# A change to a kernel

A Trainium2 kernel in Tile. Each change is traced through the code before it is run; then its result is given, and at the end why.

## The inputs

From the reference program:

~~~python
kernel_name = 'mk_pixart_seq_d1_seqx_r4_8f379d'
~~~

The reference program's inputs, by name, type and shape:

~~~text
x: float32 [8, 512, 256]
cond_1024: float32 [8, 256]
ctx_1024: float32 [8, 64, 256]
L0_xcond_ln_gamma: float32 [256]
L0_xcond_ln_beta: float32 [256]
L0_xcond_Wq: float32 [256, 256]
L0_xcond_Wk: float32 [256, 256]
L0_xcond_Wv: float32 [256, 256]
L0_xcond_router_W: float32 [768, 3]
L0_xcond_router_b: float32 [3]
L0_xcond_e_w1: float32 [3, 768, 512]
L0_xcond_e_b1: float32 [3, 512]
L0_xcond_e_w2: float32 [3, 512, 256]
L0_xcond_e_b2: float32 [3, 256]
L0_xcond_gate_w1: float32 [768, 256]
L0_xcond_gate_b1: float32 [256]
L0_xcond_gate_w2: float32 [256, 256]
L0_xcond_gate_b2: float32 [256]
L0_xcond_out_w: float32 [256, 256]
L0_xcond_out_b: float32 [256]
~~~

## The kernel

This version passes the check below. Parts that the changes do not touch are left out, as marked.

~~~python
from contextlib import ExitStack
import concourse.bass as bass
import concourse.tile as tile
from concourse import mybir
from concourse.masks import make_identity
from concourse._compat import with_exitstack
F32 = mybir.dt.float32
AF = mybir.ActivationFunctionType
ALU = mybir.AluOpType
AX = mybir.AxisListType
PSUM = bass.MemoryType.PSUM
@with_exitstack
# ... lines 13 to 36 left out
):
    nc = tc.nc
    P = 128
    B, T, H = x.shape
    CT = context.shape[1]
    E, C3, RH = e_w1.shape
    KH = H // P
    NT = T // P
    RC = RH // P
    NE = E * RC
# ... lines 47 to 49 left out
    ED = E - 1
# ... lines 51 to 53 left out
    const = ctx.enter_context(tc.tile_pool(name="const", bufs=1))
    dram = ctx.enter_context(tc.tile_pool(name="dram", bufs=2, space=bass.MemoryType.DRAM))
    setup = ctx.enter_context(tc.tile_pool(name="setup", bufs=2))
    xpool = ctx.enter_context(tc.tile_pool(name="xpool", bufs=2))
    npool = ctx.enter_context(tc.tile_pool(name="npool", bufs=2))
    work = ctx.enter_context(tc.tile_pool(name="work", bufs=2))
    hpool = ctx.enter_context(tc.tile_pool(name="hpool", bufs=1))
    psum = ctx.enter_context(tc.tile_pool(name="psum", bufs=1, space=PSUM))
    spare = []
    bank_of = {}
    def bank(i, name):
        ps = psum.tile([P, 512], F32, tag=f"b{i}", name=name)
        bank_of[ps.name] = i
        return ps
    def spares(*banks):
        spare[:] = banks
    def misc(name):
        spare.append(spare.pop(0))
        return bank(spare[-1], name)
# ... lines 73 to 82 left out
    TB = 32
    NH = T // 2
    NJ = NH // TB
# ... lines 86 to 92 left out
    def load_x(b):
        x_sb[b] = xpool.tile([P, NT, H], F32, tag="x", name=f"x_{b}")
        j, a = b // 2, b % 2
        if j == 0:
            rows = x[b].rearrange("(t p) d -> p t d", p=P)
# ... lines 98 to 102 left out
    def load_x_blocks(b):
        S["xb", b] = xpool.tile([P, KH, T], F32, tag="xb", name=f"xb_{b}")
# ... lines 105 to 109 left out
    NX = B * CT // P
# ... lines 111 to 125 left out
    rows = scr[:, P : 2 * P]
# ... lines 127 to 162 left out
    w1 = const.tile([P, 2 * KH, R0 + ED], F32, tag="w1", name="w1")
# ... lines 164 to 174 left out
        (a11, a12), (a21, a22) = a
# ... lines 176 to 205 left out
    vT = const.tile([P, KH, B * CT], F32, tag="vT", name="vT")
# ... lines 207 to 223 left out
    def wake(n):
        if not ps_wake:
            ps_wake.append(misc("ps_wake"))
# ... lines 227 to 229 left out
    def small_transposes():
        pt = either("pt_rows")
        nc.tensor.transpose(pt[:, :P], rows, ident)
        nc.vector.tensor_copy(cols, pt[:, :NR])
        nc.gpsimd.tensor_copy(b2T[:, :, :E], b2_c.rearrange("p e k -> p k e"))
        nc.vector.tensor_copy(
            condT[:, :, :B], pt[:, NR : NR + KH * B].rearrange("p (b k) -> p k b", k=KH)
        )
    def context_transposes(d):
        pt = either(f"pt_ctx_{d}").rearrange("p (k b t q) -> p k b t q", k=KH, b=B, t=NX // 2)
        for k in range(KH):
            for t in range(NX // 2):
                nc.tensor.transpose(
                    pt[:, k, :, t, :], ctx_sb[:, d * (NX // 2) + t, k : H : KH], ident
                )
        dst = ctxT.rearrange("p k (b h c) -> p (k b) h c", b=B, h=2)[:, :, d, :]
        src = pt.rearrange("p k b t q -> p (k b) (t q)")
        (nc.scalar.copy if d else nc.vector.tensor_copy)(dst, src)
    def transpose_weights(dst, w_sb, name, evacuate, in_order=False):
        pt = either(f"pt_{name}")
        for k in range(KH):
            for i in range(KH):
                nc.tensor.transpose(
                    pt[:, k * H + i * P : k * H + (i + 1) * P], w_sb[:, i, k * P : (k + 1) * P], ident
                )
        if in_order:
            dst = dst.rearrange("p k (q i) -> p k i q", i=KH)
            pt = pt.rearrange("p (k i q) -> p k i q", k=KH, i=KH)
        else:
            dst = dst.rearrange("p k n -> p (k n)")
        evacuate(dst, pt)
    def project(w_sb, src, evacuate, name, ms=range(KH), parts=1):
        def part(t, h):
            return t.rearrange("p (b h c) -> p b h c", b=B, h=parts)[:, :, h, :]
# ... lines 264 to 272 left out
    def keep_v(m, ps):
        nc.scalar.copy(vT[:, m, :], ps)
    def join_keys():
        ps = either("ps_kq").rearrange("p (m n) -> p m n", n=H)
# ... lines 277 to 282 left out
        nc.scalar.copy(wkqT, ps)
    def keep_m(m, ps):
        ps = ps.rearrange("p (b c) -> p b c", c=CT)
        first = m0[:, m * B : (m + 1) * B]
        nc.scalar.copy(first, ps[:, :, 0])
        nc.vector.tensor_tensor(
            mr[:, m, :, 1:], ps[:, :, 1:], first.unsqueeze(2).to_broadcast([P, B, CT - 1]), ALU.subtract
        )
    rbias = const.tile([P, NP, ED], F32, tag="rbias", name="rbias")
    def row_half(i):
        return slice(i * CT, (i + 1) * CT)
    rbd = dram.tile([2, NP, ED], F32, tag="rbd", name="rbd")
    def router_anchor():
        ps = either("ps_rb")
        for k in range(KH):
            nc.tensor.matmul(
                ps[:ED, :B], rwd[:, 2 * KH + k, :], condT[:, k, :B], start=(k == 0), stop=False
            )
        for k in range(KH):
            nc.tensor.matmul(
                ps[:ED, :B], rw2[:, k, :ED], beta_c[:, k : k + 1].to_broadcast([P, B]),
                start=False, stop=(k == KH - 1),
            )
        dst = rrow.rearrange("e (i j) -> e j i", i=2)
        src = ps[:ED, :B].rearrange("e (j i) -> e j i", i=2)
        nc.scalar.activation(dst, src, AF.Identity, bias=rb_c[:, 0:1])
    def store_router_anchor():
        nc.gpsimd.dma_start(rbd.rearrange("i j e -> e (i j)"), rrow)
    def load_router_column():
        nc.gpsimd.dma_start(
            rw_all.rearrange("p d e -> p (d e)"),
            router_W[:H, :].rearrange("d e -> (d e)").partition_broadcast(P),
        )
        nc.gpsimd.dma_start(gamma_all, ln_gamma.partition_broadcast(P))
    def router_column():
        nc.gpsimd.tensor_tensor(gg, rw_all[:, :, ED], rw_all[:, :, 0], ALU.subtract)
        nc.gpsimd.tensor_tensor(gg, gg, gamma_all, ALU.mult)
    def spread_router_bias():
        for i in range(2):
            nc.gpsimd.dma_start(
                rbias[row_half(i), :, :].rearrange("p j e -> p (j e)"),
                rbd[i].rearrange("j e -> (j e)").partition_broadcast(CT),
            )
    def store_router_rows(j):
        S["vrd", j] = dram.tile([2, ED, CT], F32, tag="vrd", name=f"vrd_{j}")
        for i in range(2):
            nc.gpsimd.dma_start(
                S["vrd", j][i].rearrange("e c -> c e"), S["vw", j][row_half(i), R0:]
            )
    def spread_router_rows(j):
        vrd = S.pop(("vrd", j))
        S["vr", j] = work.tile([P, ED, 2, TB], F32, tag="vr", name=f"vr_{j}", bufs=1)
        for i in range(2):
            nc.gpsimd.dma_start(
                S["vr", j][row_half(i), :, :, :].rearrange("p e g c -> p (e g c)"),
                vrd[i].rearrange("e c -> (e c)").partition_broadcast(CT),
            )
    abias = const.tile([P, NCH, B], F32, tag="abias", name="abias")
    ar = {}
    def anchor_rows(g):
        n = RC if g < E else KH
        ps = (either if g == E else misc)(f"ps_ar_{g}")[:, : n * QB]
# ... lines 345 to 353 left out
    def anchor_columns(g):
        n = RC if g < E else KH
        cs = slice(g * RC, g * RC + n)
        nc.vector.tensor_tensor(
            abias[:, cs, :],
            ar[g].rearrange("p (c b) -> p c b", b=QB)[:, :, :B],
            b1_c[:, cs].unsqueeze(2).to_broadcast([P, n, B]),
            ALU.add,
        )
    w2o = const.tile([P, NE, H], F32, tag="w2o", name="w2o")
    w2s = const.tile([P, 3, NE // 2, P], F32, tag="w2s", name="w2s")
# ... lines 365 to 367 left out
    ow_sb = const.tile([P, KH, H], F32, tag="ow_sb", name="ow_sb")
    gw2_sb = const.tile([P, KH, H], F32, tag="gw2_sb", name="gw2_sb")
    gw2s = const.tile([P, 3, P], F32, tag="gw2s", name="gw2s")
    w2 = {}
    def load_blocks(dst, src):
        for k in range(dst.shape[1]):
            for i in range(P // TB):
                lo = k * P + i * TB
                nc.sync.dma_start(
                    dst[i * TB : (i + 1) * TB, k, :].rearrange("r (j c) -> r j c", c=TB),
                    src[:, lo : lo + TB].rearrange("(j r) c -> r j c", r=TB),
                )
    def late_scratch():
        scr = scratch(1, 1, "scr_wa")
        wa[1], wa[2] = by_k(scr[:, :HK], RH), by_k(scr[:, HK:], RH)
        scr = scratch(0, 2, "scr_w2")
        w2[0], w2[1] = by_k(scr[:, :HK], RH), by_k(scr[:, HK:], RH)
        scr = scratch(1, 2, "scr_w2T")
        w2[2], w2["T"] = by_k(scr[:, :HK], RH), by_k(scr[:, HK:], RH)
    def load_second(e):
        load_blocks(w2[e], e_w2[e])
    def transpose_second(e):
        for k in range(KH):
            nc.vector.transpose(w2["T"][:, k, :], w2[e][:, k, :])
    def second_layer(e):
        w2T = w2["T"]
        for i in range(0, RC, 2):
            ps = misc(f"ps_w2o_{e}_{i}")
            for d in range(2):
                for k in range(KH):
                    nc.tensor.matmul(
                        ps[:, d * H : (d + 1) * H], w2T[:, k, (i + d) * P : (i + d + 1) * P], ow_sb[:, k, :],
# ... lines 400 to 402 left out
            nc.scalar.copy(w2o[:, c : c + 2, :].rearrange("p c n -> p (c n)"), ps)
# ... lines 404 to 410 left out
    def second_bias():
        ps = misc("ps_b2o")[:, : KH * QB]
# ... lines 413 to 422 left out
        for i in range(KH):
            nc.vector.tensor_scalar(
                b2o[:, i, 1:], b2o[:, i, 1:], b2o[:, i, 0:1], None, ALU.subtract
            )
        nc.vector.tensor_tensor(b2o[:, :, 0], b2o[:, :, 0], ob_c, ALU.add)
    S = {}
# ... lines 429 to 432 left out
    def statistics(b, t0, t1):
        j, i = b // 2, b % 2
        if b % 2 == 0 and t0 == 0:
            S["mv", j] = work.tile([P, 2, NT, nc.vector.BN_AGGR_DIM], F32, tag="mv", name=f"mv_{j}")
        for t in range(t0, t1):
            st = work.tile([P, nc.vector.BN_STATS_DIM], F32, tag="st", name=f"st_{b}_{t}")
# ... lines 439 to 441 left out
    def deviation(b):
        aggregate()
        j, i = b // 2, b % 2
        S["sd", b] = work.tile([P, NT], F32, tag="sd", name=f"sd_{b}")
        nc.scalar.activation(S["sd", b], S["mv", j][:, i, :, 1], AF.Sqrt, bias=eps_t)
    def normalize(b, t0=0, t1=NT):
        mv = S["mv", b // 2][:, b % 2]
        if t0 == 0:
            S["rstd", b] = work.tile([P, NT], F32, tag="rstd", name=f"rstd_{b}")
# ... lines 451 to 453 left out
        for t in range(t0, t1):
            nc.vector.tensor_scalar(
                xn[:, t, :], x_sb[b][:, t, :], mv[:, t, 0:1], rstd[:, t : t + 1], ALU.subtract, ALU.mult
            )
        S["xn", b] = xn
    def scale_x(dst, k, src, vector):
        if vector:
            nc.vector.tensor_scalar(
                dst, src, gamma_c[:, k : k + 1], beta_c[:, k : k + 1], ALU.mult, ALU.add
            )
        else:
            nc.scalar.activation(
                dst, src, AF.Identity, bias=beta_c[:, k : k + 1], scale=gamma_c[:, k : k + 1]
            )
    def transpose_x(b, banks):
        S["nxT", b] = npool.tile([P, KH, T], F32, tag="nxT", name=f"nxT_{b}")
        for k in range(KH):
            pt = banks[k](f"pt_x_{b}_{k}")
            for t in range(NT):
# ... lines 473 to 476 left out
    def logits(j):
        if ("lg", j) not in S:
            S["lg", j] = work.tile([P, E, NJ], F32, tag="lg", name=f"lg_{j}")
            nc.gpsimd.memset(S["lg", j][:, 0, :], 0.0)
        return S["lg", j]
    def router_part(b, t0=0, t1=NT):
        j, a = b // 2, b % 2
        lg = logits(j)
        junk = work.tile([P, H], F32, tag="pv", name=f"junk_{b}", bufs=1)
        sums = lg[:, 2, a * NT : (a + 1) * NT]
        if j == 0:
            sums = work.tile([P, NT], F32, tag="ls", name=f"ls_{b}")
        for t in range(t0, t1):
# ... lines 490 to 492 left out
        if j == 0:
            for h in range(2):
                for q in range(NT):
                    nc.gpsimd.tensor_copy(
                        lg[side(a, h), 2, q::NT], sums[q * TB : (q + 1) * TB, 2 * h : 2 * h + 2]
                    )
    def store_x(b):
        j, a = b // 2, b % 2
        if a == 0:
            S["xd", j] = dram.tile([2, T, H], F32, tag="xd", name=f"xd_{j}")
        for i, h in SIDES:
            nc.sync.dma_start(tile_rows(S["xd", j][i], a, h), S["xn", b][side(i, h), :, :])
    def regroup_x(b):
        xg = work.tile([P, KH, T], F32, tag="xg", name=f"xg_{b}", bufs=1)
        load_blocks(xg, S["xd", b // 2][b % 2])
        S["xg", b] = xg
    def transpose_blocks(b):
        xg = S.pop(("xg", b))
        nxT = npool.tile([P, KH, T], F32, tag="nxT", name=f"nxT_{b}")
# ... lines 512 to 515 left out
    def combine_x(j, engine, ts=range(4)):
        b11, b21, b12, b22 = (S["nxT", 2 * j + i][:, k, :] for i in range(2) for k in range(KH))
        if 0 in ts:
            S["T", j] = work.tile([P, 3, T], F32, tag="T", name=f"T_{j}", bufs=1)
        t1, t2, t4 = (S["T", j][:, i, :] for i in range(3))
        t3 = b12
        for i, (dst, p, q) in enumerate(((t1, b12, b11), (t2, b22, t1), (t3, b22, b12), (t4, b21, t2))):
            if i in ts:
                engine.tensor_tensor(dst, p, q, ALU.subtract)
    def scores(j):
        ps = misc(f"ps_s_{j}")
# ... lines 527 to 536 left out
        w = work.tile([P, 2, NJ, TB], F32, tag="w", name=f"w_{j}", bufs=1)
# ... lines 538 to 542 left out
        mx = work.tile([P, NJ], F32, tag="mx", name=f"mx_{j}")
        nc.vector.tensor_reduce(mx, tokens, AX.XY, ALU.max)
        sm = work.tile([P, NJ], F32, tag="sm", name=f"sm_{j}")
        S["sm", j] = sm
        if j == 0:
            nc.vector.tensor_tensor(w, w, by_token(mx), ALU.subtract)
            nc.scalar.activation(w, w, AF.Exp, scale=SCALE)
            return
        nmx = work.tile([P, NJ], F32, tag="nmx", name=f"nmx_{j}")
# ... lines 552 to 557 left out
    def sum_weights(j):
        nc.vector.tensor_reduce(
            S["sm", j], S["w", j].rearrange("p g j c -> p j g c"), AX.XY, ALU.add
        )
    def by_token(a):
        return a.unsqueeze(1).unsqueeze(3).to_broadcast([P, 2, NJ, TB])
    def softmax(j):
        w, sm = S["w", j], S.pop(("sm", j))
        rs = work.tile([P, NJ], F32, tag="rs", name=f"rs_{j}")
        nc.vector.reciprocal(rs, sm)
        nc.vector.tensor_tensor(w, w, by_token(rs), ALU.mult)
    def turn_weights(j):
        wT, w = work.tile([P, T], F32, tag="wT", name=f"wT_{j}", bufs=1), S["w", j]
        S["wT", j] = wT
        nc.vector.transpose(wT, w.rearrange("p g j c -> p (g j c)"))
        for i, h in SIDES:
            nc.vector.transpose(
                wT[side(i, 1 - h), h * NH : (h + 1) * NH],
                w[side(i, h), 1 - h, :, :].rearrange("p j c -> p (j c)"),
            )
    def router_logits(j):
        w, lg, vr = S["w", j], S["lg", j], S["vr", j]
        le = work.tile([P, ED, NJ], F32, tag="le", name=f"le_{j}")
        for e in range(ED):
            pv = work.tile([P, 2, NJ, TB], F32, tag="pv", name=f"pv_{j}_{e}", bufs=1)
            nc.vector.tensor_tensor(
                pv, w, vr[:, e, :, :].unsqueeze(2).to_broadcast([P, 2, NJ, TB]), ALU.mult
            )
            nc.vector.tensor_reduce(
                le[:, e, :], pv.rearrange("p g j c -> p j g c"), AX.XY, ALU.add
            )
        nc.vector.tensor_tensor(
            lg[:, 1:, :], lg[:, 1:, :], rbias[:, j, :].unsqueeze(2).to_broadcast([P, ED, NJ]), ALU.add
        )
        nc.vector.tensor_tensor(lg[:, 1:, :], le, lg[:, 1:, :], ALU.add)
        mx = work.tile([P, NJ], F32, tag="rmx", name=f"rmx_{j}")
        nc.vector.tensor_reduce(mx, lg.rearrange("p e j -> p j e"), AX.X, ALU.max)
        nc.vector.tensor_tensor(
            lg, lg, mx.unsqueeze(1).to_broadcast([P, E, NJ]), ALU.subtract
        )
    def router_exp(j):
        S["ex", j] = work.tile([P, E, NJ], F32, tag="ex", name=f"ex_{j}")
# ... lines 600 to 602 left out
    def router(j):
        ex = S.pop(("ex", j))
        sm = work.tile([P, NJ], F32, tag="rsm", name=f"rsm_{j}")
        nc.vector.tensor_reduce(sm, ex.rearrange("p e j -> p j e"), AX.X, ALU.add)
        rs = work.tile([P, NJ], F32, tag="rrs", name=f"rrs_{j}")
        nc.vector.reciprocal(rs, sm)
        nc.vector.tensor_tensor(
            pr[:, : E * NJ].rearrange("p (e j) -> p e j", j=NJ),
            ex, rs.unsqueeze(1).to_broadcast([P, E, NJ]), ALU.mult,
        )
    def spread_probabilities(j):
        n = E * NJ
        prT = work.tile([P, TB], F32, tag="prT", name=f"prT_{j}", bufs=1)
        nc.vector.transpose(prT, pr)
        pd = dram.tile([len(SIDES), E * NH], F32, tag="pd", name=f"pd_{j}")
        for q, (i, h) in enumerate(SIDES):
# ... lines 619 to 621 left out
        S["pb", j] = work.tile([P, 2, 2, E, NH], F32, tag="pb", name=f"pb_{j}", bufs=1)
# ... lines 623 to 627 left out
    def value_weights(j, g, copy=nc.scalar.copy, whole=True):
        if ("vw", j) not in S:
            S["vw", j] = work.tile([P, R0 + ED], F32, tag="vw", name=f"vw_{j}", bufs=1)
        n0, n1 = (g * RH, (g + 1) * RH) if g < E else (G0, R0 + ED)
        vw = S["vw", j][:, n0:n1]
        ps = misc(f"ps_vw_{j}_{g}")[:, : n1 - n0]
        for k in range(KH):
            nc.tensor.matmul(
                ps,
                vT[:, k, j * 2 * CT : (j + 1) * 2 * CT],
                w1[:, KH + k, n0:n1],
                start=(k == 0),
                stop=(k == KH - 1),
            )
# ... lines 642 to 651 stand in the diff
    U, Z, Y = {}, {}, {}
    last_half, finished = {}, {}
    def product(ps, lhsT, rhs, start=False):
        return nc.tensor.matmul(ps, lhsT, rhs, start=start, stop=True, skip_group_check=not start)
    def half_product(ps, lhsT, rhs, half, start=False):
        prior_half, prior = last_half.get(ps.name, (half, None))
        if prior_half == half or start:
            ins = product(ps, lhsT, rhs, start)
        else:
            tag = bank_of[ps.name]
            if tag not in finished:
                finished[tag] = [tc.alloc_semaphore(f"half_{tag}"), 0]
            finished[tag][1] += 1
            prior.then_inc(finished[tag][0])
            group = f"half_{tag}_{finished[tag][1]}"
            tc.add_to_no_dep_group(group, prior.ins)
            tc.no_tile_sem_insts.add(prior.ins.name)
            nc.tensor.wait_ge(*finished[tag])
            ins = product(ps, lhsT, rhs, start)
            tc.declare_fence(ins.ins, group=group)
        last_half[ps.name] = half, ins
    def read_bank(ps):
        last_half.pop(ps.name, None)
    def fresh(j, e):
        for n, y, z in zip(PAIRS[e], (4, 6), Z_BANKS[e]):
            Y[n], Z[n] = bank(y, f"ps_y_{j}_{n}"), bank(z, f"ps_z_{j}_{n}")
    def evidence(j, groups, W=None):
        todo = []
        for n, new in groups:
            c = 2 * GROUPS[n]
            for i, ps in ((0, Y[n] if new else U[n]), (1, Z[n])):
                todo.append((ps, i, c + (i if new else 1 - i), new))
        if W is not None:
            c = 2 * GROUPS[0]
            todo[:0] = [(Y[0], 0, c, False), (Z[0], 1, c, False)]
# ... lines 687 to 693 stand in the diff
        c = 2 * GROUPS[n] + d
        return S["h", i, c // RC][:, c % RC, :]
    def silu(j, n, i, d, src=None):
        c = 2 * GROUPS[n] + d
        h = chunk(n, i, d)
        nc.scalar.activation(
            h, h if src is None else src, AF.Silu, bias=abias[:, c, 2 * j + i : 2 * j + i + 1]
        )
    def add(n, i, d, part):
        h = chunk(n, i, d)
        nc.vector.tensor_tensor(h, h, part, ALU.add)
    def keep_part(n, i, d, part):
        nc.scalar.copy(chunk(n, i, d), part)
    def hidden(j, q, k, i):
        return S["h", i, 2 * q // RC][:, (2 * q + k) % RC, :]
    def nx_operands(j, n, which):
        q = GROUPS[n]
        c = 2 * q
        A, Bx, T_ = S["nxT", 2 * j], S["nxT", 2 * j + 1], S["T", j]
        def a(k, d):
            return w1[:, k, (c + d) * P : (c + d + 1) * P]
        dst, lhsT, rhs = {
            1: (U, a(0, 0), A[:, 0, :]),
            2: (Y, a(1, 0), A[:, 1, :]),
# ... lines 718 to 723 left out
        return dst[n], lhsT, rhs
    def nx_product(j, n, which, start=False):
        product(*nx_operands(j, n, which), start=start)
# ... lines 727 to 735 left out
    def weigh_chunk(j, m, i, d):
        q = GROUPS[m]
        if d is None:
            b12 = hidden(j, q, 0, 1)
            nc.vector.tensor_tensor(b12, b12, hidden(j, q, 0, 0), ALU.subtract)
# ... lines 741 to 743 left out
    def gate_layer(j, steps):
        n = 0
        for i in range(2):
            for k in range(KH):
                S["hg", i, k] = hpool.tile([P, T], F32, tag=f"hg{i}{k}", name=f"hg_{2 * j + i}_{k}")
        U[n], Z[n], Y[n] = (bank(i, f"ps_{u}_{j}_{n}") for i, u in ((0, "u"), (2, "z"), (3, "y")))
# ... lines 750 to 754 left out
        spares(7, 5)
        nx_product(j, n, 5, True)
        keep_part(n, 1, 1, Z[n])
        for step in steps.get("gate first", ()):
# ... lines 759 to 762 left out
        for step in steps.get("gate early", ()):
            step()
        nx_product(j, n, 3)
        for step in steps.get("gate", ()):
            step()
        nx_product(j, n, 7)
        add(n, 1, 1, U[n])
        for step in steps.get("gate end", ()):
# ... lines 771 to 773 left out
        W = bank(1, f"ps_w_{j}")
        fresh(j, 0)
        evidence(j, [(m, True) for m in PAIRS[0]], W=W)
        add(n, 0, 0, Y[n])
        add(n, 1, 0, Z[n])
        add(n, 1, 1, W)
        silu(j, n, 0, 0)
    def finish_groups(j, groups):
        for n in groups:
            silu(j, n, 0, 1, U[n])
            if n:
                add(n, 1, 0, Z[n])
# ... lines 786 to 788 left out
    def expert_layer(j, e, steps):
        a, b = PAIRS[e]
        def run(point):
            for step in steps.get((e, point), ()):
                step()
        if e:
            finish_groups(j, PAIRS[e - 1])
        run("S")
        for i in range(2):
            S["h", i, e] = h_tile(i, e, f"h_{2 * j + i}_{e}")
        U[a] = bank(3, f"ps_u_{j}_{a}")
# ... lines 800 to 803 left out
        U[b] = bank(1, f"ps_u_{j}_{b}")
# ... lines 805 to 811 left out
        if e > 1 or e and j:
            weigh(j, 4)
            run("W")
            weigh(j, 1)
        spares(*Z_BANKS[1 - e % 2])
        nx_product(j, a, 2)
        add(a, 0, 0, Y[a])
        nx_product(j, a, 5)
        keep_part(a, 1, 1, Z[a])
        run("A")
# ... lines 822 to 827 left out
        add(b, 0, 0, Y[b])
# ... lines 829 to 831 left out
        spares(*Z_BANKS[1 - e % 2], 4, 6)
        run("B")
        for n in (a, b):
            nx_product(j, n, 7)
            add(n, 1, 1, U[n])
        for n in (a, b):
            weigh_early(n)
        run("C")
        if e:
            weigh(j, 6 if j or e > 1 else 10)
        for n in (a, b):
            silu(j, n, 1, 1)
            weigh_rest(n)
        for n in (a, b):
            nx_product(j, n, 3)
        run("D")
        for n in (a, b):
            nx_product(j, n, 4)
        if e + 1 < E:
            fresh(j, e + 1)
# ... lines 852 to 857 stand in the diff
        "P1.1 Z.1 | w11.0 s00.0 s11.0",
        "P4.0 Z.2 | st0.0",
        "U.0 P1.1 | st0.1 st0.2",
        "P5.2 Z.0 | k00.1 st0.3",
        "P1.2 P4.0 | k11.2 a10.0",
        "P2.3 P5.1 | st1.0 s10.0 st1.1 s01.0",
        "Y.2 P1.2 | st1.2",
        "P2.1 V.2 | st1.3 k00.2 g0 dev",
        "P6.1 P2.2 | g1",
        "P1.3 P3.2 | a00.2",
        "P6.2 P6.1 | g2 g3",
        "P3.2 P1.3 | k10.1 nm0.0",
        "Y.1 P5.3 | nm0.1 k00.3 nm0.2",
        "P5.1 Z.3 | nm0.3 xd0 s00.2 nm1.0 nm1.1",
        "Y.3 P6.2 | k11.1 nm1.2 nm1.3 xd1 xb0 xg xb1",
        "P7.1 P2.1 | w00.2 k10.2 lg0.0",
        "P5.3 P2.3 | a10.2",
        "P6.3 P7.1 | a00.1 s10.2 a00.3 k11.3",
        "P7.2 V.1 | a11.1 s00.1",
        "P1.4 P6.3 | w10.2 s00.3 w00.1",
        "Y.4 P7.2 | s11.1 w00.3 k10.3",
        "P1.6 P1.4 | a11.2",
        "U.1 P3.3 | w11.1 s11.2 lg0.1 k00.4",
        "P4.1 V.3 | w11.2",
        "U.2 P1.6 | lg0.2 lg0.3",
        "P4.2 P4.1 | lg1.0 k00.6 lg1.1",
        "P6.4 P3.1 | s01.1 lg1.2 lg1.3",
        "P7.3 P4.2 | w01.1",
        "P3.1 P6.4 | df.2 s01.2",
        "P6.6 P7.3 | w01.2 k10.4 a10.1",
        "P3.3 P5.6 | a11.3 s10.1",
        "P1.5 P6.6 | a10.3 s11.3 w10.1",
        "P7.4 Z.6 | s10.3 w11.3 k10.6",
        "P2.4 P1.5 | w10.3",
        "P4.3 P5.5 | df.1 k00.5 df.3",
        "U.3 P2.4 |",
        "P5.6 Z.5 | a00.4",
        "P6.5 P4.3 | s00.4 k11.6 w00.4",
        "P7.6 Z.4 | s01.3",
        "P5.5 P6.5 | w01.3",
        "P2.5 P7.6 | k10.5 k11.5",
        "Y.5 P3.6 | a11.6",
        "Y.6 P7.4 | s11.6 w11.6",
        "P7.5 P5.4 |",
        "P4.6 V.5 |",
        "P5.4 P7.5 |",
        "U.6 P3.5 | k11.4 a11.5",
        "P2.6 V.6 | a11.4 s11.5 s11.4 w11.5",
        "P3.5 P2.5 | w11.4",
        "P4.5 V.4 | a10.5",
        "U.5 P2.6 | a00.5 s10.5 s00.5",
        "U.4 P3.4 | w10.5 a00.6",
        "P4.4 P4.5 | w00.5 s00.6",
        "P3.6 P4.6 | df.5 s01.5 w00.6",
        "P3.4 P4.4 | s01.6 a10.6",
# ... lines 913 to 923 left out
    def half_layers(j):
        W = {}
        banks_of = {"U": U, "V": Z, "Y": Y, "Z": Z, "W": W}
        def target(kind, n):
            role = kind[0] if kind[0] != "P" else nx_role(kind)
            dst = banks_of[role]
            key = f"{'Z' if role == 'V' else role}.{n}"
            fresh_ = (n or role == "W") and (j, key) not in opened
            if fresh_:
                opened.add((j, key))
                dst[n] = bank(HOME[key], f"ps_{key[0].lower()}_{j}_{n}")
            return dst, fresh_
        def nx_role(kind):
            return {"2": "Y", "3": "Z", "5": "Z"}.get(kind[1], "U")
        def half(token, k):
            kind, n = token.split(".")
            n = int(n)
            dst, start = target(kind, n)
            rows = row_half(k)
            if kind[0] == "P":
                ps, lhsT, rhs = nx_operands(j, n, int(kind[1]))
                half_product(ps, lhsT[rows, :], rhs[rows, :], k, start)
# ... lines 946 to 952 stand in the diff
            "vw": lambda: value_differences(j, 1),
            "r": lambda: (router(j), spread_probabilities(j)),
            "xb0": lambda: load_x_blocks(2 * j),
            "xb1": lambda: load_x_blocks(2 * j + 1),
            **{f"g{n}": lambda n=n: gate_differences(j, (n,)) for n in range(4)},
        }
        ahead = {
            "dev": lambda: [deviation(b0 + i) for i in range(2)],
            "xd0": lambda: store_x(b0),
            "xd1": lambda: store_x(b0 + 1),
            "xg": lambda: regroup_x(b0),
        }
        by_tile = {"st": statistics, "nm": normalize, "lg": router_part}
        def step(token):
# ... lines 967 to 969 left out
            if token in ahead or token[:2] in by_tile:
                if j + 1 == NP:
                    return
                if token in ahead:
                    ahead[token]()
                    return
                i, t = int(token[2]), int(token[4])
                by_tile[token[:2]](b0 + i, t, t + 1)
# ... lines 978 to 988 left out
            elif kind == "w11" and not n:
                add(n, 1, 1, W[0])
                read_bank(W[0])
            elif kind[0] == "w":
                weigh_chunk(j, n, i, d)
            elif kind[0] == "a":
                part = {(0, 0): Y, (1, 1): U, (1, 0): Z}[i, d][n]
                add(n, i, d, part)
                read_bank(part)
            elif kind == "s01":
# ... lines 999 to 1006 left out
        for slot in SLOTS:
            products, steps = slot.split("|")
            for k, token in enumerate(products.split()):
                half(token, k)
# ... lines 1011 to 1014 left out
    def gate_differences(j, steps=range(4)):
        (b11, b12), (b21, b22) = [[S["hg", i, k] for i in range(2)] for k in range(2)]
        if 0 in steps:
            gate_sums[j] = [
                work.tile([P, T], F32, tag=tag, name=f"g_{name}_{j}", bufs=n)
                for name, tag, n in (("t2", "r21", 1), ("t3", "yb", 2), ("t4", "yb", 2))
            ]
        t2, t3, t4 = gate_sums[j]
        todo = ((b12, b12, b11), (t2, b22, b12), (t3, t2, b11), (t4, b21, t2))
        for n in steps:
            dst, p, m = todo[n]
            nc.vector.tensor_tensor(dst, p, m, ALU.subtract)
    def outputs(j, steps):
        last = j == NP - 1
        def run(point):
            for step in steps.get(point, ()):
                step()
# ... lines 1032 to 1034 left out
        def scratch_x(tag):
            return work.tile([P, T], F32, tag=tag, name=f"g_{tag}_{j}", bufs=1)
        def gate(k, i, src, part=None):
            if part is not None:
                nc.vector.tensor_tensor(hg[k][i], src, part, ALU.add)
                src = hg[k][i]
            nc.scalar.activation(hg[k][i], src, AF.Sigmoid, bias=gb2_c[:, k : k + 1])
        t2, t3, t4 = gate_sums.pop(j)
        g1, g2, g22 = scratch_x("r11"), scratch_x("r12"), scratch_x("r22")
        u, z, y = (bank(i, f"ps_g{n}_{j}") for n, i in (("u", 0), ("z", 2), ("y", 4)))
        product(u, gw[0][0], b11, start=True)
        product(z, gw2s[:, S1, :], b12, start=True)
# ... lines 1047 to 1050 left out
        nc.scalar.copy(g1, u)
        nc.scalar.copy(g22, z)
        spares(6, 7, 4)
        product(y, gw[0][1], b21, start=True)
        product(u, gw2s[:, S2, :], t2)
        nc.scalar.copy(g2, u)
        finish_silu()
        gate(0, 0, g1, y)
        product(z, gw2s[:, S4, :], b22)
        gate(0, 1, g2, z)
        product(u, gw[1][0], t3)
        gate(1, 1, g22, u)
        run("begin")
        weigh_last()
        run("gate")
        NQ = NE // 2
# ... lines 1067 to 1074 stand in the diff
        def subtract(dst, other):
            (k, i), (k2, i2), (k3, i3) = dst, *other
            for e in range(E):
                d, p, m = (
                    S["h", ii, e].rearrange("p (q k) t -> p q k t", k=2)[:, :, kk, :]
                    for kk, ii in ((k, i), (k2, i2), (k3, i3))
                )
                nc.vector.tensor_tensor(d, p, m, ALU.subtract)
        def bias_sum(role, i, row):
            r = work.tile([P, T], F32, tag=role, name=f"{role}_{j}", bufs=1)
            nc.scalar.activation(
                by_side(r), pb[:, row, :, 1, :], AF.Identity, bias=b2o[:, i, 0:1],
                scale=b2o[:, i, 1:2],
            )
            for e in range(2, E):
                nc.vector.scalar_tensor_tensor(
                    by_side(r), pb[:, row, :, e, :], b2o[:, i, e : e + 1], by_side(r), ALU.mult, ALU.add
                )
            return r
        def keep(r, ps):
            nc.vector.tensor_tensor(r, r, ps, ALU.add)
        def store(yb, i, row, ts, queues):
            rows_out = out[2 * j + row, ts, :].rearrange("(j r) c -> r j c", r=TB)
            for m in range(P // TB):
                lo = i * P + m * TB
                queues[m % len(queues)].dma_start(
                    rows_out[:, :, lo : lo + TB],
                    yb[m * TB : (m + 1) * TB, ts].rearrange("r (j c) -> r j c", c=TB),
                )
        def finish(r, ps, i, row):
            yb = work.tile([P, T], F32, tag="yb", name=f"yb_{2 * j + row}_{i}")
            nc.vector.tensor_tensor(r, r, ps, ALU.add)
            nc.vector.tensor_tensor(r, r, S["hg", row, i], ALU.mult)
            nc.vector.transpose(yb, r)
            nc.gpsimd.tensor_tensor(yb, yb, S["xb", 2 * j + row][:, i, :], ALU.add)
            store(yb, i, row, slice(0, T), (nc.sync,))
        def finish_early(r, i, row):
            xb = S["xb", 2 * j + row][:, i, :]
            yb = work.tile([P, T], F32, tag="yb", name=f"yb_{2 * j + row}_{i}")
            nc.vector.transpose(yb, xb)
            nc.vector.tensor_tensor(r, r, S["hg", row, i], ALU.mult)
            nc.vector.tensor_tensor(r, r, yb, ALU.add)
# ... lines 1117 to 1120 left out
        def finish_late(r, ps, i, row):
            g = gated(ps, i, row, slice(0, T))
            nc.vector.tensor_tensor(r, r, g, ALU.add)
            nc.vector.transpose(g, r)
            store(g, i, row, slice(0, T), (nc.sync,))
        r11, r22, r12, r21 = (
            bias_sum(f"r{i + 1}{row + 1}", i, row) for i, row in ((0, 0), (1, 1), (0, 1), (1, 0))
        )
        ug = u
        u, y, z = (bank(i, f"ps_{n}2_{j}") for i, n in ((1, "u"), (3, "y"), (5, "z")))
        experts(u, lambda q: a(q, 0, 0), 0, 0, start=True)
        product(ug, gw[1][1], t4)
        gate(1, 0, ug)
        keep(r11, u)
        run("P1")
        experts(z, combo(S1), 0, 1, start=True)
        subtract((0, 1), ((1, 1), (0, 1)))
        keep(r22, z)
        subtract((0, 0), ((0, 1), (0, 0)))
        run("P5")
        experts(u, combo(S2), 0, 1)
# ... lines 1142 to 1148 stand in the diff
            experts(u, lambda q: a(q, 1, 0), 0, 0)
            finish(r22, u, 1, 1)
            run("P7")
            experts(z, combo(S4), 1, 1)
            finish(r12, z, 0, 1)
            run("P3")
            experts(u, lambda q: a(q, 1, 1), 0, 1)
            finish(r21, u, 1, 0)
            run("P4")
            return
        def turn_rest(r):
            rest = work.tile([P, 2, NT, P], F32, tag="xg", name="rest", bufs=1)
            for n, part in enumerate((S["hg", 0, 0], r)):
                pt = misc(f"pt_rest_{n}")
                for t in range(NT):
                    ts = slice(t * P, (t + 1) * P)
                    nc.tensor.transpose(pt[:, ts], part[:, ts], ident)
                nc.scalar.copy(rest[:, n, :, :].rearrange("p t c -> p (t c)"), pt)
            return rest
        def token_experts(ps, t):
            for q in range(NQ):
                product(ps, hidden(j, q, 1, 0)[:, t * P : (t + 1) * P], a(q, 0, 1), start=q == 0)
        def finish_rows(y, rest, ps, t, queue):
            nc.vector.tensor_tensor(y, ps, rest[:, 0, t, :], ALU.mult)
            nc.vector.tensor_tensor(y, y, rest[:, 1, t, :], ALU.add)
            queue.dma_start(out[2 * j, t * P : (t + 1) * P, :P], y)
        subtract((0, 1), ((1, 0), (0, 1)))
        experts(z, combo(S4), 1, 1)
        finish_early(r11, 0, 0)
        finish_early(r21, 1, 0)
        finish(r12, z, 0, 1)
        experts(u, lambda q: a(q, 1, 0), 0, 0)
        finish(r22, u, 1, 1)
        rest = turn_rest(r11)
        experts(u, lambda q: a(q, 1, 1), 0, 1)
        tokens = [bank(b, f"ps_tokens_{b}")[:, :P] for b in (2, 0, 5, 3)]
        for t in range(NT):
            token_experts(tokens[t], t)
        finish_late(r21, u, 1, 0)
        y = work.tile([P, NT, P], F32, tag="yb", name="y_rows")
        for t in range(NT):
            finish_rows(y[:, t, :], rest, tokens[t], t, nc.sync if t % 2 else nc.scalar)
    with tc.manual_schedule(engines=None):
# ... lines 1192 to 1196 left out
        for d in range(2):
            half = slice(d * NX // 2, (d + 1) * NX // 2)
            nc.sync.dma_start(ctx_sb[:, half, :], ctx_rows[:, half, :])
        nc.sync.dma_start(wv_sb, pairs_of(Wv))
        load_table(AF.Sqrt)
        load_x(0)
        load_x(1)
# ... lines 1204 to 1210 left out
        transpose_weights(wqT, wq_sb, "wq", nc.scalar.copy, True)
# ... lines 1212 to 1215 left out
        statistics(0, 0, NT)
# ... lines 1217 to 1219 left out
        statistics(1, 0, NT)
# ... lines 1221 to 1226 left out
        transpose_x(0, (misc, misc))
        load_router_column()
        value_weights(0, E)
        transpose_x(1, (misc, either))
# ... lines 1231 to 1236 left out
        combine_x(0, nc.vector, (0, 1))
        scores(0)
        anchor_rows(0)
        combine_x(0, nc.gpsimd, (2,))
        router_column()
        spread_router_bias()
        combine_weights(0)
        spread_router_rows(0)
        sum_weights(0)
        softmax(0)
        turn_weights(0)
        late_scratch()
        load_anchor(1)
        load_anchor(2)
        nc.sync.dma_start(ow_sb, rows_of(out_w))
        nc.sync.dma_start(gw2_sb, rows_of(gate_w2))
        load_second(0)
        for j in range(NP):
            within, between = {}, {}
            def put(where, n, step, *args):
                where.setdefault(n, []).append(lambda: step(*args))
            if j == 0:
                put(within, "gate first", value_weights, 0, 0, nc.scalar.copy, False)
                put(within, "gate early", value_differences, 0, 0)
                put(within, "gate early", value_weights, 0, 1, nc.scalar.copy, False)
                put(within, "gate", load_table, AF.Silu)
                put(within, (0, "S"), combine_x, 0, nc.vector, (3,))
                put(within, (0, "S"), value_differences, 0, 1)
                put(within, (0, "S"), router_part, 0)
                put(within, (0, "A"), router_part, 1)
                put(within, (0, "A"), load_x, 2)
                put(within, (0, "A"), load_x, 3)
                put(within, (0, "B"), combine_weights, 1)
                put(within, (0, "B"), combine_weights, 2)
                put(within, (0, "B"), combine_gate)
                put(within, (0, "A"), router_logits, 0)
                put(within, (0, "A"), load_second, 1)
                put(within, (0, "C"), transpose_second, 0)
                put(within, (0, "C"), value_weights, 0, 2)
                put(within, (0, "C"), anchor_rows, 1)
                put(within, (0, "C"), anchor_columns, 1)
                put(within, (0, "C"), anchor_rows, 2)
                put(within, (0, "C"), second_bias)
                put(within, (0, "C"), router_exp, 0)
                put(within, (0, "D"), router, 0)
                put(within, (0, "C"), load_second, 2)
                put(within, (0, "D"), second_layer, 0)
                put(within, (0, "D"), spread_probabilities, 0)
                put(within, (0, "D"), combine_second, 0)
                put(within, (1, "A"), transpose_second, 1)
                put(within, (1, "B"), second_layer, 1)
                put(within, (1, "B"), combine_second, 1)
                put(within, (1, "C"), transpose_second, 2)
# ... lines 1290 to 1306 stand in the diff
                    for b in (b0, b1):
                        put(within, (1, "S"), deviation, b)
                    for b in (b0, b1):
                        put(within, (1, "S"), normalize, b)
                        put(within, (1, "S"), store_x, b)
                    put(within, (1, "C"), regroup_x, b0)
                    put(within, (1, "B"), router_part, b0)
                    put(within, (1, "B"), router_part, b1)
                put(between, "begin", transpose_blocks, b0)
                put(between, "gate", regroup_x, b1)
                put(between, "begin", value_weights, j + 1, E)
# ... lines 1318 to 1331 stand in the diff
            else:
                for e in range(E):
                    expert_layer(j, e, within)
            outputs(j, between)
_INS = ["x", "cond_1024", "ctx_1024"] + [
    "L0_xcond_" + n
    for n in (
        "ln_gamma", "ln_beta", "Wq", "Wk", "Wv", "router_W", "router_b", "e_w1", "e_b1", "e_w2",
        "e_b2", "gate_w1", "gate_b1", "gate_w2", "gate_b2", "out_w", "out_b",
    )
]
_OUTS = [((8, 512, 256), "float32")]
def kernel(**inputs):
    import numpy as _np
    import concourse.bacc as _bacc
# ... lines 1347 to 1355 left out
    for i, (shape, dtype) in enumerate(_OUTS):
# ... lines 1357 to 1363 left out
~~~

## The check

Each version is built for the chip and then run in the instruction-level simulator with its race detector on. The run must end, and the outputs must be finite and agree with the reference within bounds. A version can fail by a data race, a semaphore race, a deadlock, NaN or inf, wrong values, a read of memory that it has not written, or a refusal by the build. The simulator fills memory that was never written with NaN and refuses most reads of bytes that still belong to an earlier tile. Tile gives a tile its slot at its first write; tiles of one tag take their slots in the order in which the code first writes them, while other ready work may be reordered; a deadlock over slots is found when the kernel is built.

## Change 1, to the kernel above

~~~diff
--- before.py
+++ after.py
@@ -642,10 +642,143 @@
         copy(vw, ps)
         if whole and g < E:
             value_differences(j, g)
+    def values(j, c=0):
+        return S["vw", j] if j < 2 or c >= NE else w1[:, KH + j - 2, :]
     def value_differences(j, g):
-        odd = S["vw", j][CT:, g * RH : (g + 1) * RH]
+        odd = values(j)[CT:, g * RH : (g + 1) * RH]
         odd = odd.rearrange("p (q i c) -> p q i c", i=2, c=P)
         nc.vector.tensor_tensor(odd[:, :, 0, :], odd[:, :, 0, :], odd[:, :, 1, :], ALU.subtract)
+    V = {}
+    def values_together(e, point):
+        pool_add = lambda dst, a, b: nc.gpsimd.tensor_tensor(dst, a, b, ALU.add)
+        pool_sub = lambda dst, a, b: nc.gpsimd.tensor_tensor(dst, a, b, ALU.subtract)
+        def v(j, k):
+            return vT[:, k, j * P : (j + 1) * P]
+        def w(k, g):
+            return w1[:, KH + k, g * RH : (g + 1) * RH]
+        def out(g):
+            return S["vw", 1][:, g * RH : (g + 1) * RH]
+        def home(tag, *names):
+            t = work.tile([P, T], F32, tag=tag, name=f"v_{names[0]}", bufs=2 if tag == "yb" else 1)
+            n = len(names)
+            for m, name in enumerate(names):
+                V[name] = t[:, m * (T // n) : (m + 1) * (T // n)]
+            return t
+        def chain(c, n):
+            V[c] = bank(n, f"ps_v{c}")
+        def add_product(c, lhsT, rhs, start=False):
+            product(V[c], lhsT, rhs, start=start)
+        def single(c, lhsT, rhs, dst):
+            ps = misc(f"ps_v{c}")
+            product(ps, lhsT, rhs, start=True)
+            nc.scalar.copy(dst, ps)
+        def read(c, dst, sign=1):
+            if sign > 0:
+                nc.scalar.copy(dst, V[c])
+            else:
+                nc.scalar.mul(dst, V[c], -1.0)
+        at = e, point
+        if at == (1, "S"):
+            home("yb", "F1")
+            home("r11", "F3")
+            pairs = home("w", "a9", "a1", "a11", "a7").rearrange("p (n c) -> p n c", c=P)
+            home("yb", "na4", "na2", "a5", "a3")
+            home("r21", "G1")
+            t = xpool.tile([P, KH, T], F32, tag="xb", name="v_t")
+            V["t5"], V["t21"] = t[:, 0, :], t[:, 1, :]
+            t = xpool.tile([P, KH, T], F32, tag="xb", name="v_u")
+            V["t6"], V["t22"] = t[:, 0, :], t[:, 1, :]
+            home("r12", "t1")
+            home("r22", "t31")
+            pool_add(V["F1"], w(1, 0), w(1, 1))
+            pool_add(V["F3"], V["F1"], w(0, 0))
+            every = vT[:, :, P:].rearrange("p k (n c) -> p k n c", c=P)
+            pool_sub(pairs[:, :3, :], every[:, 0, :, :], every[:, 1, :, :])
+            pool_sub(V["na4"], v(2, 1), v(3, 1))
+            pool_sub(V["na2"], V["na4"], v(2, 0))
+            pool_sub(V["a3"], V["a1"], V["a11"])
+            pool_add(V["a11"], V["a9"], V["a11"])
+            pool_add(V["a5"], v(1, 1), v(2, 1))
+            pool_add(V["G1"], w(0, 0), w(1, 0))
+            pool_add(V["a7"], v(1, 1), v(2, 0))
+        elif at == (1, "A"):
+            chain("c1", 5)
+            spares(7)
+            add_product("c1", v(3, 1), w(1, 1), True)
+            read("c1", w(1, 1))
+        elif at == (1, "B"):
+            spares(7, 4, 6)
+            add_product("c1", V["na2"], V["F3"])
+            read("c1", V["t21"])
+            t = xpool.tile([P, NT, H], F32, tag="x", name="v_x2").rearrange("p t d -> p (t d)")
+            V["F5"], V["Fb"] = t[:, :T], t[:, T:]
+            t = xpool.tile([P, NT, H], F32, tag="x", name="v_x3").rearrange("p t d -> p (t d)")
+            V["G3"], V["G2"] = t[:, :T], t[:, T:]
+            pool_add(V["F3"], V["F3"], w(0, 1))
+        elif at == (1, "C"):
+            add_product("c1", V["a1"], V["F1"])
+            read("c1", V["t1"], -1)
+            single("c6", V["a5"], w(1, 2), V["t6"])
+            pool_add(V["G2"], w(1, 0), w(1, 2))
+            pool_add(V["G3"], w(0, 0), w(0, 2))
+        elif at == (1, "D"):
+            single("c5", V["na4"], V["G1"], V["t5"])
+            add_product("c1", V["a3"], w(0, 0))
+            read("c1", w(1, 0), -1)
+            pool_add(V["F5"], V["F3"], w(0, 2))
+            pool_sub(V["t21"], V["t21"], V["t5"])
+            pool_add(w(0, 0), V["t1"], V["t5"])
+            pool_add(V["Fb"], V["G2"], V["G3"])
+            t = home("pv", "na8", "na6", "nv2", "na10").rearrange("p (n c) -> p n c", c=P)
+            ahead = vT[:, 0, 2 * P :].rearrange("p (n c) -> p n c", c=P)
+            nc.scalar.mul(t[:, 2:, :], ahead, -1.0)
+            pool_sub(t[:, :2, :], t[:, 2:, :], v(1, 0).unsqueeze(1).to_broadcast([P, 2, P]))
+            pool_sub(V["na10"], V["na10"], V["a9"])
+        elif at == (2, "C"):
+            chain("c3", 6)
+            add_product("c3", V["nv2"], V["F3"], True)
+            read("c3", V["t31"])
+            pool_sub(V["t21"], V["t21"], V["t31"])
+        elif at == (2, "D"):
+            add_product("c3", V["a7"], V["F5"])
+            read("c3", V["t22"])
+            pool_add(V["F5"], V["F5"], w(1, 2))
+            pool_add(V["t22"], V["t22"], V["t6"])
+        elif at == (2, "E"):
+            t = work.tile([P, 3, T], F32, tag="T", name="v_T", bufs=1)
+            V["t33"], V["t4"], V["G5"] = (t[:, n, :] for n in range(3))
+            add_product("c3", V["na8"], w(0, 2))
+            read("c3", V["t33"])
+            pool_add(V["G5"], V["Fb"], w(0, 1))
+            pool_add(V["G3"], V["G3"], w(0, 1))
+        elif at == (E, "begin"):
+            spares(4)
+            chain("c2", 6)
+            add_product("c2", v(1, 1), V["F5"], True)
+            read("c2", out(2))
+            chain("c4", 7)
+            add_product("c4", v(3, 0), w(0, 1), True)
+            read("c4", V["t4"])
+            pool_sub(w(0, 2), V["t22"], out(2))
+            pool_sub(out(2), out(2), V["t33"])
+            pool_add(w(1, 1), w(1, 1), V["t4"])
+            nc.gpsimd.tensor_copy(w(0, 1), V["t21"])
+        elif at == (E, "P1"):
+            add_product("c2", V["na6"], V["Fb"])
+            read("c2", out(1))
+            add_product("c4", V["na10"], V["G5"])
+            read("c4", V["t4"])
+            pool_sub(out(0), V["t33"], out(1))
+            pool_sub(out(1), out(1), V["t4"])
+        elif at == (E, "P5"):
+            spares(4, 6)
+            add_product("c4", V["a9"], V["G3"])
+            read("c4", V["t33"])
+            pool_add(out(0), out(0), V["t33"])
+        elif at == (E, "P6"):
+            add_product("c4", V["a11"], V["G2"])
+            read("c4", w(1, 2), -1)
+            pool_sub(w(1, 2), w(1, 2), w(1, 0))
     GROUPS = (NE // 2, *range(NE // 2))
     PAIRS = [(1 + 2 * e, 2 + 2 * e) for e in range(E)]
     Z_BANKS = ((5, 7), (0, 2), (5, 7))
@@ -687,7 +820,7 @@
             todo[4:4] = [(U[0], 0, c + 1, False), (W, 1, c + 1, True)]
         for ps, i, c, start in todo:
             half = slice(i * CT, (i + 1) * CT)
-            product(ps, S["vw", j][half, c * P : (c + 1) * P], S["wT", j][half, :], start=start)
+            product(ps, values(j, c)[half, c * P : (c + 1) * P], S["wT", j][half, :], start=start)
     def chunk(n, i, d):
         if n == 0:
             return S["hg", i, d]
@@ -852,6 +985,7 @@
             evidence(j, [(m, False) for m in (a, b)] + [(m, True) for m in PAIRS[e + 1]])
         else:
             evidence(j, [(m, False) for m in (a, b)])
+        run("E")
     SLOTS = (
         "Y.0 W.0 | vw",
         "P2.2 P5.2 | r a00.0",
@@ -946,7 +1080,7 @@
                 return
             c = 2 * GROUPS[n] + (k if kind in ("Y", "Z") and n else 1 - k if n else kind in ("U", "W"))
             half_product(
-                dst[n], S["vw", j][rows, c * P : (c + 1) * P], S["wT", j][rows, :], k, start
+                dst[n], values(j, c)[rows, c * P : (c + 1) * P], S["wT", j][rows, :], k, start
             )
         b0 = 2 * j + 2
         simple = {
@@ -1067,8 +1201,10 @@
         pb = S["pb", j]
         def a(q, i, k):
             return w2o[:, 2 * q + k, i * P : (i + 1) * P]
-        def experts(ps, lhs, k, i, start=False):
+        def experts(ps, lhs, k, i, start=False, point=None):
             for q in range(NQ):
+                if point is not None and q == NQ // 2:
+                    run(point)
                 product(ps, lhs(q), hidden(j, q, k, i), start=start and q == 0)
         def combo(s):
             return lambda q: w2s[:, s, q, :]
@@ -1142,7 +1278,7 @@
         keep(r12, u)
         run("P6")
         if j + 1 < NP:
-            experts(y, lambda q: a(q, 0, 1), 1, 0, start=True)
+            experts(y, lambda q: a(q, 0, 1), 1, 0, start=True, point="P2 half")
             finish(r11, y, 0, 0)
             run("P2")
             subtract((0, 1), ((1, 0), (0, 1)))
@@ -1290,17 +1426,18 @@
                 put(within, (1, "C"), anchor_columns, 2)
                 put(within, (1, "D"), second_layer, 2)
                 put(within, (1, "D"), combine_second, 2)
-            if j:
-                put(within, "gate", value_weights, j, 1, nc.scalar.copy, False)
-            else:
-                put(within, (1, "C"), load_x_blocks, 0)
+            if j == 0:
                 put(within, (2, "A"), gate_differences, 0)
-                put(within, (2, "C"), load_x_blocks, 1)
+                for e, point in ((1, "S"), (1, "A"), (1, "B"), (1, "C"), (1, "D"), (2, "A"), (2, "C"), (2, "D"), (2, "E")):
+                    put(within, (e, point), values_together, e, point)
             if j + 1 < NP:
                 b0, b1 = 2 * j + 2, 2 * j + 3
                 if j + 2 < NP:
-                    put(between, "begin", load_x, b0 + 2)
-                    put(between, "begin", load_x, b1 + 2)
+                    put(between, "begin" if j else "P6", load_x, b0 + 2)
+                    put(between, "begin" if j else "P6", load_x, b1 + 2)
+                if j == 0:
+                    put(between, "P1", load_x_blocks, 0)
+                    put(between, "P1", load_x_blocks, 1)
                 if j == 0:
                     for b in (b0, b1):
                         put(within, (0, "D"), statistics, b, 0, NT)
@@ -1318,14 +1455,21 @@
                 put(between, "begin", store_router_rows, j + 1)
                 put(between, "begin", spread_router_rows, j + 1)
                 put(between, "P5", transpose_blocks, b1)
-                put(between, "P6", value_weights, j + 1, 2)
-                put(between, "P2", scores, j + 1)
-                put(between, "P2", combine_x, j + 1, nc.gpsimd)
+                put(between, "P2 half", scores, j + 1)
+                put(between, "P2 half", combine_x, j + 1, nc.gpsimd)
                 put(between, "P7", softmax, j + 1)
-                put(between, "P7", value_weights, j + 1, 0)
+                put(between, "P7", turn_weights, j + 1)
                 put(between, "P7", router_logits, j + 1)
-                put(between, "P3", turn_weights, j + 1)
+                if j:
+                    put(between, "P5", value_differences, j + 1, 0)
+                    put(between, "P3", value_differences, j + 1, 2)
+                else:
+                    put(between, "P7", value_differences, 1, 0)
+                    put(between, "P3", value_differences, 1, 2)
                 put(between, "P3", router_exp, j + 1)
+            if j == 0:
+                for point in ("begin", "P1", "P5", "P6"):
+                    put(between, point, values_together, E, point)
             gate_layer(j, within)
             if j:
                 half_layers(j)
~~~

### Trace

**Step 1, the hunks in order.**
- `values(j, c)`: for j ≥ 2 and c < NE, reads move from `S["vw", j]` to `w1[:, KH + j - 2, :]`.
- `values_together`: 15 products on PSUM chains c1 (bank 5), c3 and c2 (bank 6), c4 (bank 7), plus two `misc` banks. It takes tags yb, r11, r12, r21, r22, w, pv, T, xb and x, and overwrites `w1[:, KH:, ...]`.
- `evidence` and `half_layers` read through `values`.
- `run("E")` comes after the last evidence of a layer.
- `experts` gains `point`; "P2 half" runs in the middle of the y product.
- `value_weights(j, 1)` goes, and so do `value_weights(j + 1, 2)` and `(j + 1, 0)`. Block loads move to "P1", and j = 0's `load_x` moves to "P6".
- `scores` and `combine_x` go to "P2 half", `turn_weights` to "P7", and `value_differences` to P5/P7/P3.

**Step 2, sizes.** x is [8, 512, 256], so T = 512, KH = 2, NP = 4. `w(k, g)` feeds [P, T] homes, so RH = 512, RC = 4, NE = 12. `vT[:, :, P:]` has 384 columns, three blocks for j = 1..3. All products are 128 × 128 by 128 × 512, one bank each. Pool works only on SBUF; PSUM is read by `nc.scalar.copy` and `nc.scalar.mul`. Operands are legal.

**Step 3, is the algebra right?** Write Ajk and Bkg.
- c1 starts at A31B11, which goes to w(1,1).
- Adding (A21-A31-A20)(B00+B10+B11) gives t21.
- Adding (A20-A21)(B10+B11) gives -((A20-A21+A31)B00 + A31B10), negated into t1.
- Adding a3·B00 leaves -(A30B00+A31B10), negated into w(1,0): row 3, column 0, correct.
- t5 = (A21-A31)(B00+B10), and t1+t5 = A20B00+A21B10, correct.
- With S = B00+B10+B11+B01, t31 = -A20·S, and t21-t5-t31 = A20B01+A21B11, correct.
- t22 + t6 - A11(S+B02+B12) = A20B02+A21B12, correct.
- t33 = A11(S+B02)-A10B02, so out(2) = A10B02+A11B12.
- out(1) reduces to A10B01+A11B11. out(0), after the P5 addition, reduces to A10B00+A11B10.
- c4 ends at -A30(B00+B02)-A31(B10+B12); negated, less w(1,0), it is A30B02+A31B12.

All nine outputs are right.

**Step 4, are raw weights lost before a last use?** w(1,0) is overwritten in (1,D), after G1 and G2. w(0,0) goes after `add_product("c1", V["a3"], w(0, 0))`. w(0,2) goes in "begin", after na8's product in (2,E). w(0,1) is copied over after c4's first product reads it. `value_weights(0, 2)` sits in (0,C), earlier than every overwrite. Later `value_weights(j, E)` reads columns from G0, which these writes do not reach. The bodies of `anchor_rows` and `combine_weights` are partly left out, and nothing is claimed of them.

**Step 5, SBUF slots.**
- yb's two homes and r21's G1 end by (1,D); `gate_differences` claims those tags in (2,A).
- r11 (F3) and r22 (t31) end in (2,C), r12 in (1,D); `outputs` takes them later.
- w ends at P6 with a11, and `scores(1)` is at "P2 half".
- pv ends at P1, before `router_logits(1)` at P7.
- T is retaken in (2,E), after `nx_product(j, n, 4)`, and ends at P5.
- xb's t21 and t22 end in "begin"; the block loads follow in P1.

No cycle among these.

**Step 6, tag x at P6.** The list is `load_x 4`, `load_x 5`, then `values_together(E, "P6")`, which still reads G2 in v_x3. Does `load_x(5)` stall for ever? x_4 can take v_x2, whose last reader is Fb at P1. x_5 waits for G2's product on TensorE. That product needs a11, G2 and bank 7, none of which comes from x_5. The wait crosses engines in one direction only and resolves.

**Step 7, PSUM in layer e = 1.** Point A: `spares(*Z_BANKS[1 - e % 2])` gives (5, 7). The callback then runs `chain("c1", 5)`, so ps_vc1 occupies tag b5, and the psum pool has `bufs=1`. Its accesses are a product in A, one in B, one in C and one in D, with reads between; it cannot be released before (1,D). The callback's `spares(7)` protects bank 5 for now.

Before point B the layer itself runs `spares(*Z_BANKS[1 - e % 2], 4, 6)`, so spare = [5, 7, 4, 6]. Bank 5 is back in the list. Does something call `misc` before the callback's `spares(7, 4, 6)`? The (1,B) list is filled in put order: `second_layer, 1`, `combine_second, 1`, then `values_together`, then the two `router_part` calls. The first is a `misc` user: `ps = misc(f"ps_w2o_{e}_{i}")`. `misc` pops the head, 5, and returns `bank(5, ...)`.

**Step 8, following that request.** ps_w2o_1_0 is first written by `nc.tensor.matmul`. It needs the only b5 slot, which ps_vc1 holds. ps_vc1 is released only after `add_product("c1", V["na2"], V["F3"])` in B and the C and D products. All are TensorE instructions written after the blocked matmul. The body stands under `tc.manual_schedule(engines=None)`, and `half_product`, with its hand-placed `nc.tensor.wait_ge`, depends on TensorE keeping the written order. Under that order the matmul waits on a release behind it in its own queue: a cycle. Unlike step 6, both ends are on one engine. If TensorE work could be reordered, the c1 product in B would be free to go ahead, since it needs nothing from `second_layer`.

**Step 9, the remaining bank places.** In (1,D) `second_layer(2)` draws from (4, 6) after c6 took 7, and c5 then takes 7: free. c3 on bank 6 starts in (2,C), after Y[b] on 6 was added. In "begin", `spares(4)` comes before c2 on 6 and c4 on 7. `spares(4, 6)` follows c2's last read at P1. No second conflict shows.

**Step 10, the reads through `values`.** For j = 2, 3 the differences on columns 0 and 2 come at P5 and P3 of the previous j, and column 1 comes at "vw". For j = 1, out(0) is complete at P5 and differenced at P7. Columns c ≥ NE stay in `S["vw", j]`, written by `value_weights(j + 1, E)`. All are written before read.

**Step 11, weighing.** Arithmetic, SBUF slots and moved reads hold. The one fault found is bank 5, requested by `second_layer(1)` while chain c1 is open on it. With TensorE in written order this is certain and would be met as a slot deadlock at build, before anything runs. The forecast is a deadlock, with doubt only over how strictly the manual schedule holds TensorE's order.

Verdict before the run: it deadlocks (chance of passing: 22 in 100).

### Result

The version deadlocked.

~~~text
DeadlockException: Deadlock detected!
Tile ps_w2o_1_0_754 (needed by I-755, InstMatmult from kernel.py::398) is waiting for a slot of tag 'b5' of pool 'psum' (bufs=1); all of that tag's slots are held by ps_vc1_741.
Tile xg_3_1002 (needed by I-1003, InstDMACopy from kernel.py::376) is waiting for a slot of tag 'xg' of pool 'work' (bufs=1); all of that tag's slots are held by xg_2_801.
If the tiles on a line above must be live at the same time, raise bufs= for their tag or give some of them another tag.
  line 1503, in kernel: with _tile.TileContext(nc) as tc:
~~~

## Trying a fix

Steps 7 and 8 found it: ps_w2o_1_0_754 is second_layer(1) taking b5 while ps_vc1_741 is open. The xg_3_1002 line follows from it, as xg_2_801 awaits transposes behind the blocked matmul. Repair: narrow the spare list before second_layer(1) runs.

~~~diff
--- before.py
+++ after.py
@@ -1421,4 +1421,5 @@
                 put(within, (0, "D"), combine_second, 0)
                 put(within, (1, "A"), transpose_second, 1)
+                put(within, (1, "B"), spares, 7, 4, 6)
                 put(within, (1, "B"), second_layer, 1)
                 put(within, (1, "B"), combine_second, 1)
~~~

second_layer(1) now draws banks 7 and 4, both already evacuated; its third spare is 6. The callback then resets the same list, so c6 and c5 keep 7 and second_layer(2) keeps 4 and 6. Bank 5 stays with c1 until fresh claims it after D. With TensorE free, xg_2 is transposed and released at "begin". The remaining risk is a fault hidden by this early stop, in the slot handovers of x or in left-out lines that read raw weights. Chance of passing: 73 in 100.

The patched version passed the check.

The run confirms that this one line closes the deadlock; the patched version was not run on a chip. It cures the fault: `spares, 7, 4, 6` runs ahead of `second_layer`, so bank 5 is out of the list in time, and nothing of the change is given up. That "xg_2_801 awaits transposes" is a guess at the left-out body of `transpose_blocks`, though the `xg` wait is gone with the first fault.

## Why change 1 failed

A single-slot PSUM tag passes on only when the holder's last use is done, and neither that use nor any work it depends on may wait for the request, as work does that stands behind the request on an engine that keeps the written order. Here the last use of `ps_vc1` is the ScalarE read in (1, D), and it needs TensorE products that stand behind the request. The rule comes from `bufs=1` on the psum pool and from TensorE keeping the written order, which is inferred; the deadlock agrees with it. Before the change no accumulation was open on bank 5 at that point, so the same `misc` call could take it safely.

On a chip. The build stops while the instructions are being ordered, so no program exists and nothing reaches a chip.

The trace in hindsight. Steps 7 and 8 decided it and hold. Step 8 leaned on the manual schedule keeping TensorE's written order; the result agrees with that. Step 4 left the bodies of `anchor_rows` and `combine_weights` open. The trace did not foresee the second line on `xg`. It named no second fault, and none showed in the run: the algebra of step 3 and the handover of tag x in step 6 stand unchanged in the patched version, which passes.

To carry over. When a long-lived PSUM chain is placed on a bank that a rotating spare list also hands out, follow the list through every reset and every callback in put order, and check that no `misc` call between the chain's first product and its last read can draw that bank.
